# Modulated causal attention block with a gated token-shift channel mix

A Trainium2 kernel in raw Bass, and a series of changes to it. Each change is traced through the code, then its result is given.

The kernel runs a software pipeline over eight batches: each pass of `pipeline` but the drain handles four groups of heads, `s`, in twelve steps, `t`. TensorE computes row scores from which Vector takes maxima, transposed score columns that Activation exponentiates, value products, and the dense products of the layers, which share one PSUM tile, `dense_ps`. Row units rotate through three `row_ps` banks, and the `MT0` and `MT1` units transpose the maxima so that SP can append them as extra rows of `q_stack`. Query and key projections are split into three bf16 parts by Activation, Vector and Pool, and SP copies them into two alternating stacks. Order between engines comes from counting semaphores, such as `rows_ready`, `max_done`, `stack_filled`, and the `ready` and `free` pairs on which `claim_dense` rests.

## The inputs

The reference program's inputs, by name, type and shape:

~~~text
L0_attn_inputs: float32 [8, 1024, 256]
L0_attn_w_in: float32 [768, 256]
L0_attn_w_out: float32 [256, 256]
L0_attn_b_out: float32 [256]
L0_ffn_W_r: float32 [256, 256]
L0_ffn_W_k: float32 [256, 256]
L0_ffn_W_v: float32 [256, 256]
L0_ffn_mu_r: float32 [256]
L0_ffn_mu_k: float32 [256]
L0_c: float32 [8, 256]
L0_wmod: float32 [256, 1536]
~~~

## The kernel

This version passes the check below. Parts that the changes do not touch are left out, as marked.

~~~python
from contextlib import ExitStack
import concourse.bass as bass
from concourse import mybir
F32 = mybir.dt.float32
F32R = mybir.dt.float32r
BF16 = mybir.dt.bfloat16
I32 = mybir.dt.int32
ALU = mybir.AluOpType
ACT = mybir.ActivationFunctionType
AX_X = mybir.AxisListType.X
P = 128
B, N, D, H = 8, 1024, 256, 16
HD = D // H
KC = D // P
NT = N // P
G = 4
HALF = 512
QT = 256
STEPS = 12
EPS = 1e-5
SCALE = float(HD) ** -0.5
MASKED = -3.0e38
Q_PARTS = (0, 0, 0, 1, 1, 2)
K_PARTS = (0, 1, 2, 0, 1, 0)
ROWS = len(Q_PARTS) * HD
MROWS = 3
FILL = 2 * len(Q_PARTS) * 16
COL_STEPS = [(P * j, HALF, j) for j in range(4)] + [(max(HALF, P * j), N, j) for j in range(NT)]
DIAGONAL = [t for t, (q0, _, j) in enumerate(COL_STEPS) if q0 == P * j]
COL_HEADS = [{1: 4, 2: 2, 3: 1, 4: 1}[(q1 - q0) // P] for q0, q1, _ in COL_STEPS]
COL_FIRST = [sum(G // n for n in COL_HEADS[:t]) for t in range(STEPS + 1)]
COLS = COL_FIRST[STEPS]
MT0_AFTER = 3
def row_units():
    units = []
    for i in range(NT):
        spans = [(0, P * (i + 1))] if i < 4 else [(0, HALF), (HALF, P * (i + 1))]
        for second, (k0, k1) in enumerate(spans):
            width = k1 - k0
            heads = min(G, HALF // width)
            heads = 1 if heads == 3 else heads
            units += [(i, range(h, h + heads), k0, k1, second) for h in range(0, G, heads)]
    return units
ROW_UNITS = row_units()
FIRST_HALF = sum(1 for u in ROW_UNITS if u[0] < 4)
MT0 = FIRST_HALF + MT0_AFTER
ORDER = ROW_UNITS[:MT0] + ["mt0"] + ROW_UNITS[MT0:]
MT1 = len(ORDER)
UNITS = MT1 + 1
PER_STEP = [3, 3, 3, 3, 4, 4, 4, 4, 4, 3, 3, 1]
assert sum(PER_STEP) == len(ORDER)
V_STEPS, QK_STEPS, T_STEPS = (0, 1, 2, 3), (4, 6, 7, 8), (4, 6, 8, 10)
BACK_UNITS = ("out", "norm", "recept", "key", "value")
BACK_STEPS = dict(zip(BACK_UNITS, (2, 5, 9, 10, 13)))
BACK_END = 15
TAIL_LAG = 5
W_QK, W_V, W_O, W_R, W_K, W_F = 0, 1024, 1536, 2048, 2560, 3072
W_ALL = 3584
def build(nc, x, w_in_t, w_out_t, b_out, w_r_t, w_k_t, w_v_t, mu_r, mu_k, c_t, wmod, out):
    x_tiles = x.rearrange("b (t p) c -> b p t c", p=P)
    out_tiles = out.rearrange("b (t p) c -> b p t c", p=P)
    def wait(eng, sem, value):
        if not (isinstance(value, int) and value <= 0):
            eng.wait_ge(sem, value)
    with ExitStack() as ctx:
        def sb(name, shape, dt=F32):
            return ctx.enter_context(nc.sbuf_tensor(name, shape, dt))
        def ps(name, shape, dt=F32):
            return ctx.enter_context(nc.psum_tensor(name, shape, dt))
        def sem(name):
            return ctx.enter_context(nc.semaphore(name))
        passed = {name: sem(f"passed_{name}") for name in ("sp", "pool", "dve")}
        def wait_apart(eng, name, semaphore, value):
            if not (isinstance(value, int) and value <= 0):
                eng.wait_ge(semaphore, value)
                eng.sem_inc(passed[name], 1)
        col_ps = [ps(f"col_ps{i}", [P, HALF]) for i in range(3)]
        row_ps = [ps(f"row_ps{i}", [P, HALF]) for i in range(3)]
        val_ps = ps("val_ps", [P, HALF])
        dense_ps = ps("dense_ps", [P, 2, QT])
        dense_flat = dense_ps[:].rearrange("p a n -> p (a n)")
# ... lines 82 to 95 left out
        k_stack = [sb(f"k_stack{i}", [ROWS + MROWS, G, N], BF16) for i in range(2)]
        q_parts = [sb(f"q_part{i}", [P, N], BF16) for i in range(3)]
        k_parts = [sb(f"k_part{i}", [P, N], BF16) for i in range(3)]
        qk_rest = sb("qk_rest", [P, HALF])
        v_ones = sb("v_ones", [P, NT, H, HD, 2])
        weights = sb("weights", [P, 2, G, HALF])
        max_a = sb("max_a", [P, NT, G])
        max_b = sb("max_b", [P, 4, G])
        max_rest = sb("max_rest", [P, 4, G])
        max_parts = [sb(f"max_parts{i}", [P, 4, 3 * G], BF16) for i in range(2)]
        max_rows = [sb(f"max_rows{i}", [3 * G, HALF], BF16) for i in range(2)]
        val_out = [sb(f"val_out{i}", [P, HALF]) for i in range(2)]
        att = sb("att", [P, KC, N])
        sums = [sb(f"sums{i}", [P, G * HALF // 32]) for i in range(2)]
        recips = sb("recips", [P, KC, HALF])
        att_n = sb("att_n", [P, KC, N])
        o_hi = sb("o_hi", [P, KC, QT], F32R)
# ... lines 113 to 141 left out
        gate_rows = nc.dram_tensor("gate_rows", (B, 3 * D), F32, kind="Internal").ap()
        recip_rows = [nc.dram_tensor(f"recip_rows{i}", (H, HALF), F32, kind="Internal").ap() for i in range(2)]
# ... lines 144 to 221 left out
        gate_out = xa[0:B, 0:3, :]
        def attends(kind):
            return kind in ("start", "second", "mid", "last")
        def fronts(kind):
            return kind in ("first", "start", "second", "mid")
        def backs(kind):
            return kind in ("second", "mid", "last", "drain")
        def has_rows(kind, s):
            return fronts(kind) if s == G - 1 else attends(kind)
        def has_late(kind, s):
            return backs(kind) if s == 0 else attends(kind)
        def pipeline(eng, body):
            body(-1, "first")
            body(0, "start")
            body(1, "second")
            with eng.Fori(2, B - 1) as b:
                body(b, "mid")
            body(B - 1, "last")
            body(B, "drain")
        def timeline(b, kind):
            if kind == "drain":
                for t in range((G - 1) * TAIL_LAG + BACK_END):
                    at = [(b - 1, G - 1, t + STEPS)] + [(b, s, t - TAIL_LAG * s) for s in range(G)]
                    yield 0, t, [(bb, s, u) for bb, s, u in at if 0 <= u < BACK_END]
                return
            for s in range(G):
                for t in range(STEPS):
                    at = []
                    if s > 0 and backs(kind):
                        at.append((b, s - 1, t + STEPS))
                    if s == 0 and kind in ("mid", "last"):
                        at.append((b - 1, G - 1, t + STEPS))
                    if backs(kind):
                        at.append((b, s, t))
                    yield s, t, [(bb, ss, u) for bb, ss, u in at if u < BACK_END]
# ... lines 257 to 267 left out
        def quarters(b, s):
            return b * G + (s - G)
        def front_unit(b, kind, s, t):
            if s == 0 and attends(kind):
                if t in V_STEPS:
                    k = V_STEPS.index(t)
                    return "v", k, b * 4 + (k + 1)
                if t in QK_STEPS:
                    k = QK_STEPS.index(t)
                    return "qk", 4 + k, b * 8 + (4 + k + 1)
            if s == 1 and fronts(kind) and t in T_STEPS:
                k = T_STEPS.index(t)
                return "transposed", k, b * 4 + (4 + k + 1)
            if s == 2 and fronts(kind) and t in QK_STEPS:
                k = QK_STEPS.index(t)
                return "qk", k, b * 8 + (8 + k + 1)
            return None
# ... lines 285 to 289 left out
        def dense_units(b, kind):
            units = []
            for s, t, at in timeline(b, kind):
                f = front_unit(b, kind, s, t)
                if f:
                    units.append((s, t, f[0], f[2]))
                for item in at:
                    u = back_unit(*item)
                    if u:
                        units.append((s, t, *u))
            return units
        BEFORE = {"start": "first", "second": "start", "mid": "second", "last": "mid", "drain": "last"}
        def gaps(t):
            first, n = sum(PER_STEP[:t]), PER_STEP[t]
            out = [[] for _ in range(5)]
            for k in range(n):
                out[k * 5 // n].append(first + k)
            return out
        def residual(bb, s):
# ... lines 309 to 311 left out
        def _(sp):
# ... lines 313 to 330 left out
            def fill_stacks(b, s, half, sides):
# ... lines 332 to 334 left out
                lo = 64 * (s % 2)
                cols = slice(HALF * half, HALF * (half + 1))
                for side in sides:
                    stack, parts, which = ((q_stack, q_parts, Q_PARTS), (k_stack, k_parts, K_PARTS))[side]
                    for r, part in enumerate(which):
                        sp.dma_start(stack[buf][HD * r:HD * (r + 1), :, cols],
                                     parts[part][lo:lo + 64, cols]).then_inc(stack_filled[buf][half], 16)
            def place_values(b, s, half):
                hold(val_copied, b * (2 * G) + (2 * s + half + 1))
                cols = slice(HALF * half, HALF * (half + 1))
                sp.dma_start(att[64 * (s % 2):64 * (s % 2) + 64, s // 2, cols],
                             val_out[half][0:P:2, :]).then_inc(att_placed[half], 16)
                sp.dma_start(sums[half][32 * s:32 * s + 32, :],
                             val_out[half][1:P:32, :]).then_inc(att_placed[half], 16)
            def spread_recips(b, half):
# ... lines 350 to 354 left out
                for c in range(KC):
                    rows = recip_rows[half][8 * c:8 * c + 1, :]
                    sp.dma_start(recips[:, c, :], bass.AP(tensor=rows.tensor, offset=rows.offset,
                                                          ap=[[HALF, 8], [0, HD], [1, HALF]])
                                 ).then_inc(recip_in[half], 16)
            def load_residual(b, s):
# ... lines 361 to 375 left out
            def body(b, kind):
                for s in range(1 if kind == "drain" else G):
                    if has_rows(kind, s):
                        fill_stacks(b, s + 1, 1, (0,))
                    if backs(kind) and s == 0:
                        load_gates(b)
                    if backs(kind):
                        for quarter in range(G) if kind == "drain" else [s]:
                            load_residual(b, quarter)
                    if has_late(kind, s):
                        if s == 1:
                            hold(att_done, b * 2)
                        if s == 0:
                            place_values(b - 1, G - 1, 1)
                        else:
                            place_values(b, s - 1, 1)
                    if has_rows(kind, s) and not attends(kind):
                        fill_stacks(b, s + 1, 1, (1,))
                    if fronts(kind) and s == (1 if kind == "first" else 0):
                        hold(xn_a_done, b * 4 + 4)
                        sp.dma_start(xa[:], x_tiles[bass.ds(b + 1, 1)]).then_inc(xa_in, 16)
                    if attends(kind):
                        hold(max_done, unit_index(b, s - 1, MT1) + 1)
                        for part in range(3):
                            sp.dma_start(q_stack[s % 2][ROWS + part:ROWS + part + 1, :, HALF:N],
                                         max_rows[1][G * part:G * part + G, :]).then_inc(max_placed[1], 16)
                        if has_rows(kind, s):
                            fill_stacks(b, s + 1, 1, (1,))
                    if backs(kind) and s == 0:
                        load_mix_gate(b)
                        spread_recips(b - 1, 1)
                    if attends(kind):
                        if s == 0:
                            hold(att_done, b * 2 - 1)
                        place_values(b, s, 0)
                    if has_rows(kind, s):
                        hold(max_done, unit_index(b, s, MT0) + 1)
                        for part in range(3):
                            sp.dma_start(q_stack[(s + 1) % 2][ROWS + part:ROWS + part + 1, :, 0:HALF],
                                         max_rows[0][G * part:G * part + G, :]).then_inc(max_placed[0], 16)
                    if fronts(kind) if s >= 2 else attends(kind):
                        fill_stacks(b, s + 2, 0, (0, 1))
                    if attends(kind) and s == G - 1:
                        spread_recips(b, 0)
            pipeline(nc.sync, body)
# ... lines 421 to 424 left out
        def _(pool):
# ... lines 426 to 435 left out
            pool.wait_ge(consts_done, 1)
            pool.wait_ge(setup_done, 3)
            nc.gpsimd.memset(v_ones[:], 1.0).then_inc(ones_done, 1)
            pool.wait_ge(ones_done, 1)
            def rstd(var, mv, out_t, mv_done, var_done, rstd_done, count):
                wait_apart(pool, "pool", mv_done, count)
                nc.gpsimd.tensor_scalar(var[:], mv[:, :, 1], EPS, None, ALU.add).then_inc(var_done, 1)
                pool.wait_ge(var_done, count)
                nc.gpsimd.tensor_tensor(out_t[:], var[:], neg_half[:], ALU.pow).then_inc(rstd_done, 1)
            def select(b, s, t):
                wait_apart(pool, "pool", exp_done, exp_index(b, s, COL_FIRST[t + 1]))
                w = weights[:, t % 2, :, 0:P]
                nc.gpsimd.affine_select(out=w, in_=w, compare_op=ALU.is_ge, fill=0.0, base=0,
                                        pattern=[[0, G], [1, P]], channel_multiplier=-1).then_inc(sel_done, 1)
            def front(b, kind, s, t):
                unit = front_unit(b, kind, s, t - 1)
                if unit and unit[0] == "qk":
                    _, k, count = unit
                    side = (q_parts, k_parts)[k % 2]
                    cols = slice(HALF * (k % 4 // 2), HALF * (k % 4 // 2 + 1))
                    wait_apart(pool, "pool", free["qk"], count)
                    nc.gpsimd.tensor_copy(side[1][:, cols], qk_rest[:]).then_inc(part2_done, 1)
                    pool.wait_ge(part2_done, count)
                    nc.gpsimd.tensor_tensor(side[2][:, cols], qk_rest[:], side[1][:, cols],
                                            ALU.subtract).then_inc(parts_done, 1)
                if unit and unit[0] == "transposed":
                    _, k, count = unit
                    cols = slice(QT * k, QT * (k + 1))
                    pool.wait_ge(free["transposed"], count)
                    nc.gpsimd.tensor_tensor(h_lo[:, :, cols], h_full[:], h_hi[:, :, cols].bitcast(F32),
                                            ALU.subtract).then_inc(h_lo_done, 1)
                if s == 1 and fronts(kind) and t + 2 in T_STEPS:
                    k = T_STEPS.index(t + 2)
                    rstd(var_a, mv_a, rstd_a, mv_a_done, var_a_done, rstd_a_done, b * 4 + (4 + k + 1))
            def back(b, s, u):
# ... lines 471 to 519 left out
            def body(b, kind):
                for s, t, at in timeline(b, kind):
                    if attends(kind) and t in DIAGONAL:
                        select(b, s, t)
                    front(b, kind, s, t)
                    for item in at:
                        back(*item)
            pipeline(nc.gpsimd, body)
        @block.scalar
        def _(act):
# ... lines 530 to 533 left out
            act.wait_ge(setup_done, 3)
            def exps(b, s, t, c):
                q0, q1, _ = COL_STEPS[t]
                n = COL_HEADS[t]
                h = (c - COL_FIRST[t]) * n
                act.wait_ge(cols_ready, exp_index(b, s, c) + 1)
                if h == 0:
                    wait(act, val_done, val_index(b, s, t) - 1)
                bank, _ = bank_of(COLS * s + c, COLS * G)
                nc.scalar.activation(weights[:, t % 2, h:h + n, 0:q1 - q0],
                                     col_ps[bank][:, 0:n * (q1 - q0)].rearrange("p (h q) -> p h q", h=n),
                                     ACT.Exp, scale=SCALE).then_inc(exp_done, 1)
            def copy_values(b, s, half):
                act.wait_ge(val_done, val_index(b, s, 12 if half else 4))
                wait(act, att_placed[half], (b * G + s) * 32)
                nc.scalar.activation(val_out[half][:], val_ps[:], ACT.Copy).then_inc(val_copied, 1)
            def front(b, kind, s, t):
                unit = front_unit(b, kind, s, t - 1)
                if not unit:
                    return
                name, k, count = unit
                act.wait_ge(ready[name], count)
                if name == "v":
                    if k == 0:
                        wait(act, val_done, val_index(b, 0, 0))
                    nc.scalar.activation(v_ones[:, 2 * k:2 * k + 2, :, :, 0],
                                         dense_ps[:].rearrange("p a (h d) -> p a h d", h=H), ACT.Copy
                                         ).then_inc(free["v"], 1)
                if name == "qk":
                    if k % 4 == 0:
                        for i in range(2):
                            for half in range(2):
                                wait(act, stack_filled[i][half], (b * 2 + (1 if s == 0 else 2)) * FILL)
                    side, half = (q_parts, k_parts)[k % 2], k % 4 // 2
                    nc.scalar.activation(side[0][:, HALF * half:HALF * (half + 1)], dense_flat, ACT.Copy
                                         ).then_inc(part1_done, 1)
                if name == "transposed":
                    if k == 0:
                        act.wait_ge(mod_a_done, b + 2)
                    wait(act, h_lo_done, count - 1)
                    for c in range(KC):
                        nc.scalar.activation(h_full[:, c, :], dense_ps[:, c, :], ACT.Identity,
                                             bias=mod_front[:, c:c + 1], scale=mod_front[:, 2 + c:3 + c])
                    for c in range(KC):
                        last = nc.scalar.activation(h_hi[:, c, QT * k:QT * (k + 1)], dense_ps[:, c, :],
                                                    ACT.Identity, bias=mod_front[:, c:c + 1],
                                                    scale=mod_front[:, 2 + c:3 + c])
                    last.then_inc(free["transposed"], 1)
            def back(b, s, u):
                q = quarters(b, s)
                if u == 1:
                    act.wait_ge(att_done, b * 2 - (1 if s < 2 else 0))
                    wait(act, ready["out"], q)
                    nc.scalar.activation(o_hi[:], att_n[:, :, QT * s:QT * (s + 1)], ACT.Copy).then_inc(o_hi_done, 1)
                if u == 6:
                    act.wait_ge(ready["norm"], q + 1)
                    if s == 0:
                        act.wait_ge(mod_c_done, b)
                    for c in range(KC):
                        last = nc.scalar.activation(h2[s % 2][:, c, 1:1 + QT], dense_ps[:, c, :], ACT.Identity,
                                                    bias=mod_back[:, c:c + 1], scale=mod_back[:, 2 + c:3 + c])
                    last.then_inc(free["norm"], 1)
                if u == 8:
                    wait(act, ready["key"], q)
                    for m in range(2):
                        act.wait_ge(mixed_done, q * 2 + (m + 1))
                        nc.scalar.activation(mix_hi[:, m], mixed[:, m], ACT.Copy).then_inc(mix_hi_done, 1)
                if u == 10:
                    act.wait_ge(ready["recept"], q + 1)
                    wait(act, free["value"], q)
                    nc.scalar.activation(recept[:], dense_ps[:], ACT.Tanh, scale=0.5).then_inc(free["recept"], 1)
                if u == 11:
                    act.wait_ge(ready["key"], q + 1)
                    nc.scalar.activation(k_relu[:], dense_ps[:], ACT.Relu).then_inc(free["key"], 1)
                    act.wait_ge(free["key"], q + 1)
                    wait(act, ready["value"], q)
                    nc.scalar.activation(k_sq[:], k_relu[:], ACT.Square)
                    nc.scalar.activation(k_hi[:], k_relu[:], ACT.Square).then_inc(k_hi_done, 1)
            def body(b, kind):
                for s, t, at in timeline(b, kind):
                    units = range(COL_FIRST[t], COL_FIRST[t + 1]) if attends(kind) else ()
                    first, later = len(units) // 2, max(0, len(units) - 1)
                    front(b, kind, s, t)
                    for c in units[:first]:
                        exps(b, s, t, c)
                    for c in units[first:later]:
                        exps(b, s, t, c)
                    for item in at:
                        back(*item)
                    for c in units[later:]:
                        exps(b, s, t, c)
                    if t == 0 and has_late(kind, s):
                        copy_values(*((b - 1, G - 1) if s == 0 else (b, s - 1)), 1)
                    if t == 4 and attends(kind):
                        copy_values(b, s, 0)
            pipeline(nc.scalar, body)
        @block.vector
        def _(dve):
            for i in range(2):
                nc.vector.memset(k_stack[i][ROWS:ROWS + MROWS, :, :], 1.0)
            dve.wait_ge(w_hi_done, 1)
            nc.vector.tensor_tensor(w_lo[:], w_raw, w_hi[:].bitcast(F32), ALU.subtract).then_inc(setup_done, 1)
            dve.wait_ge(tanh_done, 1)
            nc.vector.scalar_tensor_tensor(c_silu, c_tanh, 1.0, c_sb, ALU.add, ALU.mult).then_inc(setup_chain, 1)
            dve.wait_ge(setup_chain, 1)
            nc.vector.tensor_scalar(c_silu, c_silu, 0.5, None, ALU.mult).then_inc(silu_done, 1)
            dve.wait_ge(mod_ready, 1)
            mods = mod_t[:].rearrange("p (b i) -> p b i", i=8)
            nc.vector.tensor_copy(mods, col_ps[0][:, 0:8 * B].rearrange("p (i b) -> p b i", b=B)
                                  ).then_inc(setup_chain, 1)
            dve.wait_ge(setup_chain, 2)
# ... lines 645 to 652 left out
            dve.wait_ge(setup_chain, 5)
            nc.vector.tensor_tensor(gate_abs, gate_abs, gate_val, ALU.max).then_inc(setup_chain, 1)
            dve.wait_ge(setup_chain, 6)
            nc.vector.tensor_scalar(gate_abs, gate_abs, 0.25, None, ALU.max).then_inc(setup_chain, 1)
            nc.vector.tensor_scalar(gate_sgn, gate_sgn, -1.0, None, ALU.add).then_inc(setup_chain, 1)
            dve.wait_ge(setup_chain, 8)
# ... lines 659 to 668 left out
            def maximum(b, s, u):
                at = unit_index(b, s, u)
                bank = row_ps[bank_of(UNITS * ((s + 1) % G) + u, UNITS * G)[0]]
                dve.wait_ge(rows_ready, at + 1)
                if u == MT1 or ORDER[u] == "mt0":
                    half = int(u == MT1)
                    wait(dve, max_placed[half], (b * G + (s + 1)) * 48)
                    nc.vector.tensor_copy(max_rows[half][:], bank[:].bitcast(BF16)[0:3 * G, 0:HALF]
                                          ).then_inc(max_done, 1)
                    return
                i, heads, k0, k1, second = ORDER[u]
                dest = (max_b[:, i - 4] if second else max_a[:, i])[:, heads[0]:heads[-1] + 1]
                nc.vector.reduce_max(dest, bank[:, 0:len(heads) * (k1 - k0)].rearrange(
                    "p (h k) -> p h k", h=len(heads)), AX_X).then_inc(max_done, 1)
                if u == FIRST_HALF - 1:
                    split_max(b, s, 0, at + 1)
                if u == MT1 - 1:
                    split_max(b, s, 1, at + 1)
            def split_max(b, s, half, upto):
# ... lines 688 to 691 left out
                if half:
                    nc.vector.tensor_tensor(src, src, max_b[:], ALU.max).then_inc(max_chain, 1)
                    chain = chain + 1
                    dve.wait_ge(max_chain, chain)
# ... lines 696 to 704 left out
            def layernorm_stats(src, stats, mv, stats_done, mv_done, count):
                for i in range(2):
                    last = nc.vector.bn_stats(stats[:, i, :], src[:, i, :])
                last.then_inc(stats_done, 1)
                wait_apart(dve, "dve", stats_done, count)
                for i in range(2):
                    last = nc.vector.bn_aggr(mv[:, i, :], stats[:, i, :])
                last.then_inc(mv_done, 1)
            def layernorm_apply(src, mv, rstd, dst, rstd_done, done, count):
# ... lines 714 to 717 left out
                last.then_inc(done, 1)
            def front(b, kind, s, t):
                if not (s == 1 and fronts(kind)):
                    return
                if t == 0:
                    nc.vector.tensor_copy(mod_front[:], mod_t[:, bass.ds(b * 8 + 8, 4)]).then_inc(mod_a_done, 1)
                if t + 1 in T_STEPS:
                    k = T_STEPS.index(t + 1)
                    wait(dve, ready["transposed"], b * 4 + (4 + k))
                    layernorm_apply(xa[:, 2 * k:2 * k + 2, :], mv_a, rstd_a, xn_a, rstd_a_done, xn_a_done,
                                    b * 4 + (4 + k + 1))
                if t + 2 in T_STEPS:
                    k = T_STEPS.index(t + 2)
                    if k == 0:
                        dve.wait_ge(xa_in, b * 16 + 32)
                    layernorm_stats(xa[:, 2 * k:2 * k + 2, :], stats_a, mv_a, stats_a_done, mv_a_done,
                                    b * 4 + (4 + k + 1))
            def rest_of_qk(b, kind, s, t):
                unit = front_unit(b, kind, s, t - 1)
                if unit and unit[0] == "qk":
                    _, k, count = unit
                    side, half = (q_parts, k_parts)[k % 2], k % 4 // 2
                    dve.wait_ge(part1_done, count)
                    wait(dve, parts_done, count - 1)
                    nc.vector.tensor_tensor(qk_rest[:], dense_flat,
                                            side[0][:, HALF * half:HALF * (half + 1)],
                                            ALU.subtract).then_inc(free["qk"], 1)
            def reciprocals(b, half):
                dve.wait_ge(att_placed[half], b * (32 * G) + 32 * G)
                nc.vector.reciprocal(sums[half][:], sums[half][:]).then_inc(recip_done, 1)
            def back(b, s, u):
                q = quarters(b, s)
                xr = residual(b, s)
                if u == 0 and s < 2:
                    dve.wait_ge(recip_in[s], b * 32)
                    wait(dve, o_lo_done, quarters(b, 0) - (2 if s == 0 else 0))
                    cols = slice(HALF * s, HALF * (s + 1))
                    nc.vector.tensor_tensor(att_n[:, :, cols], att[:, :, cols], recips[:], ALU.mult
                                            ).then_inc(att_done, 1)
                if u == 0 and s == 0:
                    nc.vector.tensor_copy(mod_back[:], mod_t[:, bass.ds(b * 8 - 4, 4)]).then_inc(mod_c_done, 1)
                if u == 3:
                    dve.wait_ge(ready["out"], q + 1)
                    ga = gates_att[:, 0:1, :].broadcast_to([P, 2, D])
                    nc.vector.tensor_tensor(gated[:], dense_ps[:], ga, ALU.mult).then_inc(free["out"], 1)
                    dve.wait_ge(free["out"], q + 1)
                    dve.wait_ge(xb_done, q + 1)
                    nc.vector.tensor_tensor(xr, xr, gated[:], ALU.add).then_inc(x1_done, 1)
                if u == 4:
                    dve.wait_ge(x1_done, q + 1)
                    layernorm_stats(xr, stats_c, mv_c, stats_c_done, mv_c_done, q + 1)
                if u == 5:
                    wait(dve, ready["norm"], q)
                    layernorm_apply(xr, mv_c, rstd_c, xn_c, rstd_c_done, xn_c_done, q + 1)
                if u == 7:
                    dve.wait_ge(diff_done, q + 1)
                    wait(dve, mix_lo_done, q * 2)
                    for m in range(2):
                        for c in range(KC):
                            last = nc.vector.scalar_tensor_tensor(
                                mixed[:, m, c, :], h2_diff[:, c, :], mus[:, m, c:c + 1],
                                h2[s % 2][:, c, 0:QT], ALU.mult, ALU.add)
                        last.then_inc(mixed_done, 1)
                if u == 14:
                    dve.wait_ge(ready["value"], q + 1)
                    wait(dve, out_done, q)
                    nc.vector.scalar_tensor_tensor(mix_out[:], recept[:], 1.0, dense_ps[:], ALU.add, ALU.mult
                                                   ).then_inc(free["value"], 1)
            def body(b, kind):
                for s, t, at in timeline(b, kind):
                    units = gaps(t) if has_rows(kind, s) else [[]] * 5
                    if t == 0 and attends(kind):
                        maximum(b, s - 1, MT1)
                    for u in units[0]:
                        maximum(b, s, u)
                    for item in at:
                        back(*item)
                    front(b, kind, s, t)
                    for u in units[1]:
                        maximum(b, s, u)
                    rest_of_qk(b, kind, s, t)
                    for u in units[2] + units[3] + units[4]:
                        maximum(b, s, u)
                    if t == 8 and s == G - 1 and attends(kind):
                        reciprocals(b, 0)
                    if t == 4 and s == 0 and backs(kind):
                        reciprocals(b - 1, 1)
            pipeline(nc.vector, body)
        @block.tensor
        def _(pe):
            pe.wait_ge(silu_done, 1)
            silu = c_silu.rearrange("p (k b) -> p k b", k=KC)
            for i, col in enumerate((0, P, D, D + P, 3 * D, 3 * D + P, 4 * D, 4 * D + P)):
                for c in range(KC):
                    nc.tensor.matmul(col_ps[0][:, B * i:B * (i + 1)], wmod_sb[:, c, col:col + P], silu[:, c, :],
                                     start=(c == 0), stop=(c == KC - 1))
            for i, col in enumerate((2 * D, 5 * D)):
# ... lines 815 to 820 left out
            def score_columns(b, s, t, c):
                q0, q1, j = COL_STEPS[t]
                n = COL_HEADS[t]
                if c in (0, COL_FIRST[4]):
                    pe.wait_ge(max_placed[t // 4], b * (48 * G) + 48 * (s + 1))
                bank, ago = bank_of(COLS * s + c, COLS * G)
                wait(pe, exp_done, exp_index(b, s, c) + (1 - ago))
                for i in range(n):
                    h = (c - COL_FIRST[t]) * n + i
                    last = nc.tensor.matmul(col_ps[bank][:, i * (q1 - q0):(i + 1) * (q1 - q0)],
                                            k_stack[s % 2][:, h, P * j:P * (j + 1)],
                                            q_stack[s % 2][:, h, q0:q1], start=(i == 0), stop=(i == n - 1),
                                            skip_group_check=True)
                last.then_inc(cols_ready, 1)
            def row_unit(b, s, u):
                at = unit_index(b, s, u)
                number, ago = bank_of(UNITS * ((s + 1) % G) + u, UNITS * G)
                bank = row_ps[number]
                if u in (0, FIRST_HALF):
                    pe.wait_ge(stack_filled[(s + 1) % 2][int(u > 0)], (b * 2 + ((s + 1) // 2 + 1)) * FILL)
                wait(pe, max_done, at + (1 - ago))
                if u == MT1 or ORDER[u] == "mt0":
                    half = int(u == MT1)
                    pe.wait_ge(max_split, b * (2 * G) + (2 * (s + 1) + half + 1))
                    for i in range(4):
                        last = nc.tensor.transpose(bank[:].bitcast(BF16)[0:3 * G, P * i:P * (i + 1)],
                                                   max_parts[half][:, i, :], ident_bf[:])
                    last.then_inc(rows_ready, 1)
                    return
                i, heads, k0, k1, _ = ORDER[u]
                width = k1 - k0
                stack = (s + 1) % 2
                diagonal = k1 == P * (i + 1)
                for n, h in enumerate(heads):
                    end = n == len(heads) - 1
                    last = nc.tensor.matmul(bank[:, n * width:(n + 1) * width],
                                            q_stack[stack][0:ROWS, h, P * i:P * (i + 1)],
                                            k_stack[stack][0:ROWS, h, k0:k1],
                                            start=(n == 0), stop=(end and not diagonal), skip_group_check=True)
                    if diagonal:
                        last = nc.tensor.matmul(bank[:, (n + 1) * width - P:(n + 1) * width], ident_bf[:],
                                                causal[:], start=False, stop=end, skip_group_check=True)
                last.then_inc(rows_ready, 1)
            def values(b, s, t):
                q0, q1, j = COL_STEPS[t]
                base = 0 if t < 4 else HALF
                if t in DIAGONAL:
                    pe.wait_ge(sel_done, b * (8 * G) + (8 * s + DIAGONAL.index(t) + 1))
# ... lines 869 to 889 left out
            def qk_unit(chunk, k):
                side, half = k % 2, k // 2
                at = D * side + P * chunk
                cols = slice(HALF * half, HALF * (half + 1))
                return product(dense_flat, w(w_hi, W_QK, 512, at, at + P), w(w_lo, W_QK, 512, at, at + P),
                               lambda c: h_hi[:, c, cols], lambda c: h_lo[:, c, cols])
            def transposes(src):
                for i in range(2):
# ... lines 898 to 901 left out
            def tokens_times(a_hi, a_lo, at):
                for i in range(2):
                    cols = slice(P * i, P * (i + 1))
                    last = product(dense_ps[:, i, :], lambda c: a_hi[:, c, cols], lambda c: a_lo[:, c, cols],
                                   w(w_hi, at, D), w(w_lo, at, D))
                return last
            def front(unit):
                name, k, count = unit
                if name == "v":
                    for i in range(2):
                        cols = slice(P * (2 * k + i), P * (2 * k + i + 1))
                        last = product(dense_ps[:, i, :], lambda c: h_hi[:, c, cols], lambda c: h_lo[:, c, cols],
                                       w(w_hi, W_V, D), w(w_lo, W_V, D))
                if name == "qk":
                    if k == 0:
                        pe.wait_ge(h_lo_done, (count - 1) // 2 + 4)
                    last = qk_unit(k // 4, k % 4)
                if name == "transposed":
                    pe.wait_ge(xn_a_done, count)
                    last = transposes(xn_a)
                last.then_inc(ready[name], 1)
            def back(b, s, u):
                unit = back_unit(b, s, u)
                if not unit:
                    return
                name, count = unit
                if name == "out":
                    pe.wait_ge(o_lo_done, count)
                    last = tokens_times(o_hi[:], o_lo[:], W_O)
                if name == "norm":
                    pe.wait_ge(xn_c_done, count)
                    last = transposes(xn_c)
                if name == "recept":
                    pe.wait_ge(mix_lo_done, count * 2 - 1)
                    last = tokens_times(mix_hi[:, 0], mix_lo[:, 0], W_R)
                if name == "key":
                    pe.wait_ge(mix_lo_done, count * 2)
                    for m in range(KC):
                        last = product(dense_ps[:, m, :], w(w_hi, W_K, D, P * m, P * (m + 1)),
                                       w(w_lo, W_K, D, P * m, P * (m + 1)),
                                       lambda c: mix_hi[:, 1, c, :], lambda c: mix_lo[:, 1, c, :])
                if name == "value":
                    pe.wait_ge(k_lo_done, count)
                    last = tokens_times(k_hi[:], k_lo[:], W_F)
                last.then_inc(ready[name], 1)
            def body(b, kind):
                dense = dense_units(b, kind)
                before = [None] if kind == "first" else [dense_units(b - 1, BEFORE[kind])[-1]]
                def claim_dense():
                    if before[0]:
                        pe.wait_ge(free[before[0][2]], before[0][3])
                    before[0] = dense.pop(0)
                for s, t, at in timeline(b, kind):
                    cols = attends(kind)
                    late = (b, s, t - 1) if t else (b - 1, G - 1, STEPS - 1) if s == 0 else (b, s - 1, STEPS - 1)
                    has_values = cols if t else has_late(kind, s)
                    unit = front_unit(b, kind, s, t)
                    backs_now = [item for item in at if back_unit(*item)]
                    work = (4 * cols + 4 * has_values + 6 * bool(unit) + 6 * len(backs_now)) or 1
                    rows = iter(range(sum(PER_STEP[:t]), sum(PER_STEP[:t + 1])) if has_rows(kind, s) else ())
                    total, state = (PER_STEP[t] if has_rows(kind, s) else 0), [0, 0]
                    def rows_after(amount):
                        state[0] += amount
                        while state[1] < min(total, (total * state[0] + work // 2) // work):
                            row_unit(b, s, next(rows))
                            state[1] += 1
                    for c in range(COL_FIRST[t], COL_FIRST[t + 1]) if cols else ():
                        score_columns(b, s, t, c)
                        if t:
                            rows_after(COL_HEADS[t])
                    if t == 0 and cols:
                        row_unit(b, s - 1, MT1)
                        rows_after(4)
                    if has_values:
                        values(*late)
                        rows_after(4)
                    if unit:
                        claim_dense()
                        front(unit)
                        rows_after(6)
                    for item in backs_now:
                        claim_dense()
                        back(*item)
                        rows_after(6)
                    rows_after(work)
            pipeline(nc.tensor, body)
def kernel(**inputs):
    import numpy as np
# ... lines 990 to 1007 left out
    args = [nc.dram_tensor(f"in_{n}", a.shape, F32, kind="ExternalInput").ap() for n, a in arrays.items()]
    out = nc.dram_tensor("out", (B, N, D), F32, kind="ExternalOutput").ap()
# ... lines 1010 to 1013 left out
~~~

## The check

Each version is built for the chip and then run in the instruction-level simulator with its race detector on. The run must end, and the outputs must be finite and agree with the reference within bounds. A version can fail by a data race (a PSUM bank conflict among them), a semaphore race, a deadlock, NaN or inf, wrong values, a read of memory that it has not written, or a refusal by the build. The simulator fills memory that was never written with NaN and refuses most reads of bytes that still belong to an earlier tile.

## Change 1, to the kernel above

~~~diff
--- before.py
+++ after.py
@@ -47,9 +47,9 @@
 ORDER = ROW_UNITS[:MT0] + ["mt0"] + ROW_UNITS[MT0:]
 MT1 = len(ORDER)
 UNITS = MT1 + 1
-PER_STEP = [3, 3, 3, 3, 4, 4, 4, 4, 4, 3, 3, 1]
+PER_STEP = [4, 3, 2, 2, 4, 4, 4, 4, 4, 3, 3, 2]
 assert sum(PER_STEP) == len(ORDER)
-V_STEPS, QK_STEPS, T_STEPS = (0, 1, 2, 3), (4, 6, 7, 8), (4, 6, 8, 10)
+V_STEPS, QK_STEPS, T_STEPS = (0, 1, 2, 3), (4, 6, 7, 8), (4, 6, 8, 11)
 BACK_UNITS = ("out", "norm", "recept", "key", "value")
 BACK_STEPS = dict(zip(BACK_UNITS, (2, 5, 9, 10, 13)))
 BACK_END = 15
@@ -448,7 +448,7 @@
                 nc.gpsimd.affine_select(out=w, in_=w, compare_op=ALU.is_ge, fill=0.0, base=0,
                                         pattern=[[0, G], [1, P]], channel_multiplier=-1).then_inc(sel_done, 1)
             def front(b, kind, s, t):
-                unit = front_unit(b, kind, s, t - 1)
+                unit = front_unit(b, kind, s, t)
                 if unit and unit[0] == "qk":
                     _, k, count = unit
                     side = (q_parts, k_parts)[k % 2]
@@ -548,7 +548,7 @@
                 wait(act, att_placed[half], (b * G + s) * 32)
                 nc.scalar.activation(val_out[half][:], val_ps[:], ACT.Copy).then_inc(val_copied, 1)
             def front(b, kind, s, t):
-                unit = front_unit(b, kind, s, t - 1)
+                unit = front_unit(b, kind, s, t)
                 if not unit:
                     return
                 name, k, count = unit
@@ -612,20 +612,17 @@
             def body(b, kind):
                 for s, t, at in timeline(b, kind):
                     units = range(COL_FIRST[t], COL_FIRST[t + 1]) if attends(kind) else ()
-                    first, later = len(units) // 2, max(0, len(units) - 1)
-                    front(b, kind, s, t)
-                    for c in units[:first]:
-                        exps(b, s, t, c)
-                    for c in units[first:later]:
+                    for c in units[:len(units) // 2]:
                         exps(b, s, t, c)
                     for item in at:
                         back(*item)
-                    for c in units[later:]:
+                    for c in units[len(units) // 2:]:
                         exps(b, s, t, c)
                     if t == 0 and has_late(kind, s):
                         copy_values(*((b - 1, G - 1) if s == 0 else (b, s - 1)), 1)
                     if t == 4 and attends(kind):
                         copy_values(b, s, 0)
+                    front(b, kind, s, t)
             pipeline(nc.scalar, body)
         @block.vector
         def _(dve):
@@ -733,7 +730,7 @@
                     layernorm_stats(xa[:, 2 * k:2 * k + 2, :], stats_a, mv_a, stats_a_done, mv_a_done,
                                     b * 4 + (4 + k + 1))
             def rest_of_qk(b, kind, s, t):
-                unit = front_unit(b, kind, s, t - 1)
+                unit = front_unit(b, kind, s, t)
                 if unit and unit[0] == "qk":
                     _, k, count = unit
                     side, half = (q_parts, k_parts)[k % 2], k % 4 // 2
@@ -793,10 +790,10 @@
                     for item in at:
                         back(*item)
                     front(b, kind, s, t)
-                    for u in units[1]:
+                    for u in units[1] + units[2] + units[3]:
                         maximum(b, s, u)
                     rest_of_qk(b, kind, s, t)
-                    for u in units[2] + units[3] + units[4]:
+                    for u in units[4]:
                         maximum(b, s, u)
                     if t == 8 and s == G - 1 and attends(kind):
                         reciprocals(b, 0)
~~~

The change handles each front unit on Activation, Pool and Vector in the step that issues it, reorders Activation's and Vector's step bodies, rebalances `PER_STEP`, and moves the last of `T_STEPS` to 11. Two things are to be checked: whether every `claim_dense` wait can be met without Vector's `maximum` calls ahead of `rest_of_qk` needing later row units, and whether `stack_filled` reaches Activation's earlier wait without depending on it.

`gaps` puts unit `k` of `n` into group `k * 5 // n`. No step has more than 4 units, so `units[4]` is always empty and Vector reduces all of a step's row units before `rest_of_qk`. The qk units stand in steps 4, 6, 7 and 8, and `BACK_STEPS` (2, 5, 9, 10 and 13, the last being step 1 of the next `s`) shares none of them. The claim on `free["qk"]` thus comes in a later step, after `rows_after(work)` has issued the qk step's units. At `s == 0`, the claims in steps 1 and 2 that follow a v unit wait only for Activation. Vector's other frees, `u == 14` in step 2 and `u == 3` in step 3, stand behind only `units[0]`, units 7 and 9, which `rows_after` issues before any claim in those steps.

At `k % 4 == 0` Activation waits for four `stack_filled` counts in units of `FILL`, 192, which is twelve DMAs of 16. The last part is the key side of half 1 for `s + 1`. SP issues it after `hold(max_done, unit_index(b, s - 1, MT1) + 1)`, a unit written and copied in step 0, and after `val_copied` from `copy_values` at `t == 0`. Activation waits only at the end of step 4, behind all of these, so the fill does not depend on that wait.

Verdict: it passes the check.

Result: the version passed the check.

## Change 2, on top of change 1

~~~diff
--- before.py
+++ after.py
@@ -47,7 +47,7 @@
 ORDER = ROW_UNITS[:MT0] + ["mt0"] + ROW_UNITS[MT0:]
 MT1 = len(ORDER)
 UNITS = MT1 + 1
-PER_STEP = [4, 3, 2, 2, 4, 4, 4, 4, 4, 3, 3, 2]
+PER_STEP = [3, 3, 3, 3, 4, 4, 4, 4, 4, 3, 3, 1]
 assert sum(PER_STEP) == len(ORDER)
 V_STEPS, QK_STEPS, T_STEPS = (0, 1, 2, 3), (4, 6, 7, 8), (4, 6, 8, 11)
 BACK_UNITS = ("out", "norm", "recept", "key", "value")
~~~

The change only restores the earlier `PER_STEP`, which redistributes the row units over the steps and puts the first second-half unit back in step 3. Two things are to be checked: whether the `stack_filled` wait at `FIRST_HALF` can be met when it comes in step 3, and whether TensorE issues the row units Vector needs before any `claim_dense` that waits for Vector to free `dense_ps`.

The first three steps hold nine units, so step 3 holds units 9, 10 and 11, and `FIRST_HALF` is 11. There TensorE waits for half 1 of the stack for `s + 1`. SP issues its query side at the head of its body of `s` and its key side after the `max_done` hold for `MT1` of `s - 1`. TensorE writes that unit and Vector copies it in step 0. The printed holds on the way are `val_copied` from `copy_values` at `t == 0`, `att_done` from Vector's `u == 0`, and `xn_a_done` from an earlier pass. None needs TensorE's step 3, so the wait is met.

Vector frees `dense_ps` after qk, out and value units. After a qk unit the next claim is in a later step, when `rows_after(work)` has issued every unit. `u == 14` falls in step 2 and `u == 3` in step 3, each behind only `units[0]`, units 6 and 9. At `s == 0` step 2 has `work` 20, and the score columns give (3 * 4 + 10) // 20 = 1 unit before the claim. Step 3 has `work` 14 and (3 * 4 + 7) // 14 = 1. For other `s`, step 2 also has 14. Each needed unit precedes its claim.

Verdict: it passes the check.

Result: the version passed the check.

## Change 3, on top of change 2

~~~diff
--- before.py
+++ after.py
@@ -49,7 +49,7 @@
 UNITS = MT1 + 1
 PER_STEP = [3, 3, 3, 3, 4, 4, 4, 4, 4, 3, 3, 1]
 assert sum(PER_STEP) == len(ORDER)
-V_STEPS, QK_STEPS, T_STEPS = (0, 1, 2, 3), (4, 6, 7, 8), (4, 6, 8, 11)
+V_STEPS, QK_STEPS, T_STEPS = (0, 1, 2, 3), (4, 6, 7, 8), (4, 6, 8, 10)
 BACK_UNITS = ("out", "norm", "recept", "key", "value")
 BACK_STEPS = dict(zip(BACK_UNITS, (2, 5, 9, 10, 13)))
 BACK_END = 15
@@ -448,7 +448,7 @@
                 nc.gpsimd.affine_select(out=w, in_=w, compare_op=ALU.is_ge, fill=0.0, base=0,
                                         pattern=[[0, G], [1, P]], channel_multiplier=-1).then_inc(sel_done, 1)
             def front(b, kind, s, t):
-                unit = front_unit(b, kind, s, t)
+                unit = front_unit(b, kind, s, t - 1)
                 if unit and unit[0] == "qk":
                     _, k, count = unit
                     side = (q_parts, k_parts)[k % 2]
~~~

The change moves the last of `T_STEPS` back to 10 and lets Pool's `front` handle a unit one step after its issue, while Activation and Vector keep the same step. Two things are to be checked: whether `parts_done` and `h_lo_done` reach their waiters with Pool's `select` ahead of the delayed work, and whether the transposed and key units can share `dense_ps` in step 10 without a circular wait.

Pool now treats the qk units of steps 4, 6, 7 and 8 in steps 5, 7, 8 and 9, and the transposed units of 4, 6, 8 and 10 in 5, 7, 9 and 11. Vector's `rest_of_qk` in step 8 waits for `parts_done` of step 7's unit, which Pool does in step 8 behind `select`. That `select` waits for the exps of step 8, which Activation finishes before its own `front`; the `u == 8` work among them waits for `mixed_done` from Vector's step 7. Activation's `h_lo_done` wait in step 10 needs Pool's step 9, behind the exps of step 9. TensorE needs the fourth count, `b * 4 + 8`, only at `s == 2`, step 4. Both semaphores reach their waiters.

In step 10 at `s == 1` TensorE claims for the transposed unit under `free["recept"]`, then for the key unit under `free["transposed"]`. Activation runs one exp, `u == 10`, which frees recept, the second exp, and then `front`, which frees transposed. Their score columns were issued first, and Vector wrote the fourth `xn_a` in step 9. Activation waits for this key unit only at `u == 11`, so no circle closes.

Verdict: it passes the check.

Result: the version passed the check.

## Change 4, on top of change 2

~~~diff
--- before.py
+++ after.py
@@ -962,13 +962,11 @@
                         while state[1] < min(total, (total * state[0] + work // 2) // work):
                             row_unit(b, s, next(rows))
                             state[1] += 1
+                    if t == 1 and cols:
+                        row_unit(b, s - 1, MT1)
                     for c in range(COL_FIRST[t], COL_FIRST[t + 1]) if cols else ():
                         score_columns(b, s, t, c)
-                        if t:
-                            rows_after(COL_HEADS[t])
-                    if t == 0 and cols:
-                        row_unit(b, s - 1, MT1)
-                        rows_after(4)
+                        rows_after(COL_HEADS[t])
                     if has_values:
                         values(*late)
                         rows_after(4)
~~~

The change moves TensorE's `row_unit(b, s - 1, MT1)` from step 0 to the start of step 1, and lets step 0's score columns issue row units through `rows_after`. Two things are to be checked: whether the `rows_ready` count on which Vector's step-0 `maximum` of `MT1` waits implies those transposes are written, and whether every `row_ps` bank is drained under `max_done` before a row unit reuses it.

Vector still calls `maximum(b, s - 1, MT1)` first in step 0 and waits for `rows_ready` at that unit's index plus one. At `b` = 0, `s` = 0 that is 40, and the 39 units of `ORDER` have given 39. TensorE's step 0 has `work` 10 and 3 units, so the second score column gives (3 * 2 + 5) // 10 = 1 and unit 0 is issued. Its increment makes 40 and releases Vector. `MT1`, number 39, belongs in `row_ps[0]`, where the last writer is unit 36, with fp32 scores. Vector reads twelve partitions of 512 bf16 values there, as "PSUM — Partial Sum Buffer" of the Trainium skill permits for any dtype. Half of those values are the low 16 bits of fp32 words, arbitrary patterns of which about one in 256 is a bf16 NaN or infinity.

The banks fail as well, but later. Unit 2, number 42, also takes `row_ps[0]`, and its reduction waits for `rows_ready` 43. Only the step-1 transposes supply that count, and their own `max_done` wait of 39 - 2 lets them overwrite unit 2. Vector's step-0 copy comes first and takes the NaN patterns in.

Verdict: it produces NaN or inf.

Result: the version produced NaN or inf.

~~~text
NonfiniteError: row_ps0 has 14 nan elements, 0.22786458333333334%
~~~

## Change 5, on top of change 2

~~~diff
--- before.py
+++ after.py
@@ -733,11 +733,11 @@
                 unit = front_unit(b, kind, s, t)
                 if unit and unit[0] == "qk":
                     _, k, count = unit
-                    side, half = (q_parts, k_parts)[k % 2], k % 4 // 2
+                    side = q_parts if k % 4 < 2 else k_parts
                     dve.wait_ge(part1_done, count)
                     wait(dve, parts_done, count - 1)
                     nc.vector.tensor_tensor(qk_rest[:], dense_flat,
-                                            side[0][:, HALF * half:HALF * (half + 1)],
+                                            side[0][:, HALF * (k % 2):HALF * (k % 2 + 1)],
                                             ALU.subtract).then_inc(free["qk"], 1)
             def reciprocals(b, half):
                 dve.wait_ge(att_placed[half], b * (32 * G) + 32 * G)
@@ -783,7 +783,7 @@
             def body(b, kind):
                 for s, t, at in timeline(b, kind):
                     units = gaps(t) if has_rows(kind, s) else [[]] * 5
-                    if t == 0 and attends(kind):
+                    if t == 1 and attends(kind):
                         maximum(b, s - 1, MT1)
                     for u in units[0]:
                         maximum(b, s, u)
~~~

The change selects the operand of Vector's `rest_of_qk` by a different split of `k` into side and half, and moves Vector's `maximum(b, s - 1, MT1)` from step 0 to step 1. Two things are to be checked: whether `rest_of_qk` subtracts the `q_parts` or `k_parts` columns that Activation wrote from the same `dense_ps` product, and whether `max_done` counts still match the order in which TensorE fills `row_ps`.

Activation writes part 0 of each projection to `(q_parts, k_parts)[k % 2]` in half `k % 4 // 2`, which agrees with `qk_unit`, where `side, half = k % 2, k // 2`. Vector now takes `q_parts` for `k % 4 < 2` and the columns of half `k % 2`. For `k` = 0 both mean `q_parts[0]`, columns 0 to 511. For `k` = 1 Activation writes `k_parts[0]`, columns 0 to 511, and `part1_done` reaches 2, but Vector reads `q_parts[0]`, columns 512 to 1023. Those columns are first written for `k` = 2, in step 7, while `k` = 1 is in step 6. In the opening pass, `b` = -1 at `s == 2`, nothing has ever been stored there, so the subtraction reads unwritten memory.

The second place is faulty too. Vector reduces units 0, 1 and 2 of `s` before copying `MT1` of `s - 1`, so unit 0's increment satisfies SP's `max_done` hold while `max_rows[1]` is still unwritten. That needs `attends(kind)`, which begins at `b` = 0. The pass at `b` = -1 reaches `rest_of_qk` at `s == 2` earlier, so the wrong operand of `rest_of_qk` is met first.

Verdict: it reads memory that it has not written, or goes out of bounds.

Result: the version read memory that it had not written, or went out of bounds.

~~~text
RuntimeError: Attempt to read data for sbuf tensor q_part0 (id: 23) accessed memory that's uninitialized
~~~
